# Buffer rings of the CIN pipeline: parity-aware slots, separate rings for the high and low halves, fewer product slots, reordered layer-2 units and gathers

A Trainium2 kernel in raw Bass, reviewed for correctness before it was run.

## The reference

~~~python
import numpy as np
import jax
import jax.numpy as jnp
def _softmax(x, axis=-1):
    return jax.nn.softmax(x, axis=axis)
def _gelu(x):
    return jax.nn.gelu(x, approximate=True)
def _silu(x):
    return jax.nn.silu(x)
def _sigmoid(x):
    return jax.nn.sigmoid(x)
def _layernorm(x, axis=-1, eps=1e-05):
    m = jnp.mean(x, axis=axis, keepdims=True)
    v = jnp.var(x, axis=axis, keepdims=True)
    return (x - m) / jnp.sqrt(v + eps)
def _scatter_add(tgt, idx, src, axis=0):
    return tgt.at[idx].add(src)
def _segment_sum(src, seg, n):
    return jax.ops.segment_sum(src, seg, n)
kernel_name = 'mk_dlrm_tower_d1_rec_r8_874bbb'
def setup_inputs(seed: int=0):
    np.random.seed(seed)
    _w = jnp.asarray
    def _rec_inputs():
        import jax
        import jax.numpy as jnp
        _tk = jax.random.key(seed)
        dense_ctx = jax.random.normal(jax.random.fold_in(_tk, 190), (512, 16), jnp.float32)
        ids = jnp.stack([jax.random.randint(jax.random.fold_in(_tk, 200 + f), (512,), 0, v, jnp.int32) for f, v in enumerate([1000, 1250, 12500, 125000, 125000, 1000, 125000, 1250, 1000, 125000, 1250, 12500, 125000, 1250, 12500, 125000, 125000, 1000, 1000, 1250, 1000, 12500, 1250, 1000, 1000, 125000, 1000, 1250, 12500, 12500, 1000, 125000, 1250, 1250, 1250, 125000, 1250, 1000, 1000])], axis=1)
        tbl_0 = 0.05 * jax.random.normal(jax.random.fold_in(_tk, 500 + 0), (1000, 16), jnp.float32)
        tbl_1 = 0.05 * jax.random.normal(jax.random.fold_in(_tk, 500 + 1), (1250, 16), jnp.float32)
        tbl_2 = 0.05 * jax.random.normal(jax.random.fold_in(_tk, 500 + 2), (12500, 16), jnp.float32)
        tbl_3 = 0.05 * jax.random.normal(jax.random.fold_in(_tk, 500 + 3), (125000, 16), jnp.float32)
        tbl_4 = 0.05 * jax.random.normal(jax.random.fold_in(_tk, 500 + 4), (125000, 16), jnp.float32)
        tbl_5 = 0.05 * jax.random.normal(jax.random.fold_in(_tk, 500 + 5), (1000, 16), jnp.float32)
        tbl_6 = 0.05 * jax.random.normal(jax.random.fold_in(_tk, 500 + 6), (125000, 16), jnp.float32)
        tbl_7 = 0.05 * jax.random.normal(jax.random.fold_in(_tk, 500 + 7), (1250, 16), jnp.float32)
        tbl_8 = 0.05 * jax.random.normal(jax.random.fold_in(_tk, 500 + 8), (1000, 16), jnp.float32)
        tbl_9 = 0.05 * jax.random.normal(jax.random.fold_in(_tk, 500 + 9), (125000, 16), jnp.float32)
        tbl_10 = 0.05 * jax.random.normal(jax.random.fold_in(_tk, 500 + 10), (1250, 16), jnp.float32)
        tbl_11 = 0.05 * jax.random.normal(jax.random.fold_in(_tk, 500 + 11), (12500, 16), jnp.float32)
        tbl_12 = 0.05 * jax.random.normal(jax.random.fold_in(_tk, 500 + 12), (125000, 16), jnp.float32)
        tbl_13 = 0.05 * jax.random.normal(jax.random.fold_in(_tk, 500 + 13), (1250, 16), jnp.float32)
        tbl_14 = 0.05 * jax.random.normal(jax.random.fold_in(_tk, 500 + 14), (12500, 16), jnp.float32)
        tbl_15 = 0.05 * jax.random.normal(jax.random.fold_in(_tk, 500 + 15), (125000, 16), jnp.float32)
        tbl_16 = 0.05 * jax.random.normal(jax.random.fold_in(_tk, 500 + 16), (125000, 16), jnp.float32)
        tbl_17 = 0.05 * jax.random.normal(jax.random.fold_in(_tk, 500 + 17), (1000, 16), jnp.float32)
        tbl_18 = 0.05 * jax.random.normal(jax.random.fold_in(_tk, 500 + 18), (1000, 16), jnp.float32)
        tbl_19 = 0.05 * jax.random.normal(jax.random.fold_in(_tk, 500 + 19), (1250, 16), jnp.float32)
        tbl_20 = 0.05 * jax.random.normal(jax.random.fold_in(_tk, 500 + 20), (1000, 16), jnp.float32)
        tbl_21 = 0.05 * jax.random.normal(jax.random.fold_in(_tk, 500 + 21), (12500, 16), jnp.float32)
        tbl_22 = 0.05 * jax.random.normal(jax.random.fold_in(_tk, 500 + 22), (1250, 16), jnp.float32)
        tbl_23 = 0.05 * jax.random.normal(jax.random.fold_in(_tk, 500 + 23), (1000, 16), jnp.float32)
        tbl_24 = 0.05 * jax.random.normal(jax.random.fold_in(_tk, 500 + 24), (1000, 16), jnp.float32)
        tbl_25 = 0.05 * jax.random.normal(jax.random.fold_in(_tk, 500 + 25), (125000, 16), jnp.float32)
        tbl_26 = 0.05 * jax.random.normal(jax.random.fold_in(_tk, 500 + 26), (1000, 16), jnp.float32)
        tbl_27 = 0.05 * jax.random.normal(jax.random.fold_in(_tk, 500 + 27), (1250, 16), jnp.float32)
        tbl_28 = 0.05 * jax.random.normal(jax.random.fold_in(_tk, 500 + 28), (12500, 16), jnp.float32)
        tbl_29 = 0.05 * jax.random.normal(jax.random.fold_in(_tk, 500 + 29), (12500, 16), jnp.float32)
        tbl_30 = 0.05 * jax.random.normal(jax.random.fold_in(_tk, 500 + 30), (1000, 16), jnp.float32)
        tbl_31 = 0.05 * jax.random.normal(jax.random.fold_in(_tk, 500 + 31), (125000, 16), jnp.float32)
        tbl_32 = 0.05 * jax.random.normal(jax.random.fold_in(_tk, 500 + 32), (1250, 16), jnp.float32)
        tbl_33 = 0.05 * jax.random.normal(jax.random.fold_in(_tk, 500 + 33), (1250, 16), jnp.float32)
        tbl_34 = 0.05 * jax.random.normal(jax.random.fold_in(_tk, 500 + 34), (1250, 16), jnp.float32)
        tbl_35 = 0.05 * jax.random.normal(jax.random.fold_in(_tk, 500 + 35), (125000, 16), jnp.float32)
        tbl_36 = 0.05 * jax.random.normal(jax.random.fold_in(_tk, 500 + 36), (1250, 16), jnp.float32)
        tbl_37 = 0.05 * jax.random.normal(jax.random.fold_in(_tk, 500 + 37), (1000, 16), jnp.float32)
        tbl_38 = 0.05 * jax.random.normal(jax.random.fold_in(_tk, 500 + 38), (1000, 16), jnp.float32)
        _rk = jax.random.fold_in(_tk, 7)
        W_top1 = 0.0606339 * jax.random.normal(jax.random.fold_in(_tk, 801), (272, 512), jnp.float32)
        W_top2 = 0.0441942 * jax.random.normal(jax.random.fold_in(_tk, 802), (512, 256), jnp.float32)
        W_top3 = 0.0625 * jax.random.normal(jax.random.fold_in(_tk, 803), (256, 1), jnp.float32)
        b_top1 = jnp.zeros((512,), jnp.float32)
        b_top2 = jnp.zeros((256,), jnp.float32)
        return (dense_ctx, ids, tbl_0, tbl_1, tbl_2, tbl_3, tbl_4, tbl_5, tbl_6, tbl_7, tbl_8, tbl_9, tbl_10, tbl_11, tbl_12, tbl_13, tbl_14, tbl_15, tbl_16, tbl_17, tbl_18, tbl_19, tbl_20, tbl_21, tbl_22, tbl_23, tbl_24, tbl_25, tbl_26, tbl_27, tbl_28, tbl_29, tbl_30, tbl_31, tbl_32, tbl_33, tbl_34, tbl_35, tbl_36, tbl_37, tbl_38, W_top1, b_top1, W_top2, b_top2, W_top3)
    dense_ctx, ids, tbl_0, tbl_1, tbl_2, tbl_3, tbl_4, tbl_5, tbl_6, tbl_7, tbl_8, tbl_9, tbl_10, tbl_11, tbl_12, tbl_13, tbl_14, tbl_15, tbl_16, tbl_17, tbl_18, tbl_19, tbl_20, tbl_21, tbl_22, tbl_23, tbl_24, tbl_25, tbl_26, tbl_27, tbl_28, tbl_29, tbl_30, tbl_31, tbl_32, tbl_33, tbl_34, tbl_35, tbl_36, tbl_37, tbl_38, W_top1, b_top1, W_top2, b_top2, W_top3 = _rec_inputs()
    def _L0_rec_setup():
        import jax, jax.numpy as jnp
        import numpy as np
        B, F, D = (1024, 39, 16)
        HIDDEN = [128, 128, 128]
        def _cin(x, Ws, bs):
            F0 = x.shape[1]
            h = x
            outs = []
            n = len(Ws)
            for i, (W, b) in enumerate(zip(Ws, bs)):
                L = W.shape[-1]
                Fk = h.shape[1]
                Wr = W.reshape(F0, Fk, L)
                z = jnp.einsum('bfd,bgd->bfgd', x, h)
                cur = jax.nn.relu(jnp.einsum('bfgd,fgl->bld', z, Wr) + b[None, :, None])
                if i != n - 1:
                    h = cur[:, :L // 2]
                    direct = cur[:, L // 2:]
                else:
                    direct = cur
                outs.append(direct)
            return jnp.concatenate(outs, axis=1).sum(-1)
        key = jax.random.key(seed)
        ks = jax.random.split(key, 8)
        x = jax.random.normal(ks[0], (B, F, D), dtype=jnp.float32)
        field_nums = [F]
        Ws, bs = ([], [])
        for i, L in enumerate(HIDDEN):
            fan_in = field_nums[0] * field_nums[-1]
            lim = np.sqrt(6.0 / fan_in)
            Ws.append(jax.random.uniform(ks[1 + i], (fan_in, L), jnp.float32, -lim, lim))
            bs.append(jnp.zeros((L,), jnp.float32))
            field_nums.append(L // 2)
        return {'x': x, 'W0': Ws[0], 'W1': Ws[1], 'W2': Ws[2], 'b0': bs[0], 'b1': bs[1], 'b2': bs[2]}
    _L0_rec_all = _L0_rec_setup()
    _L0_rec_in = {k: v for k, v in _L0_rec_all.items() if k in ('W0', 'W1', 'W2', 'b0', 'b1', 'b2')}
    del _L0_rec_all
    return {'dense_ctx': dense_ctx, 'ids': ids, 'tbl_0': tbl_0, 'tbl_1': tbl_1, 'tbl_2': tbl_2, 'tbl_3': tbl_3, 'tbl_4': tbl_4, 'tbl_5': tbl_5, 'tbl_6': tbl_6, 'tbl_7': tbl_7, 'tbl_8': tbl_8, 'tbl_9': tbl_9, 'tbl_10': tbl_10, 'tbl_11': tbl_11, 'tbl_12': tbl_12, 'tbl_13': tbl_13, 'tbl_14': tbl_14, 'tbl_15': tbl_15, 'tbl_16': tbl_16, 'tbl_17': tbl_17, 'tbl_18': tbl_18, 'tbl_19': tbl_19, 'tbl_20': tbl_20, 'tbl_21': tbl_21, 'tbl_22': tbl_22, 'tbl_23': tbl_23, 'tbl_24': tbl_24, 'tbl_25': tbl_25, 'tbl_26': tbl_26, 'tbl_27': tbl_27, 'tbl_28': tbl_28, 'tbl_29': tbl_29, 'tbl_30': tbl_30, 'tbl_31': tbl_31, 'tbl_32': tbl_32, 'tbl_33': tbl_33, 'tbl_34': tbl_34, 'tbl_35': tbl_35, 'tbl_36': tbl_36, 'tbl_37': tbl_37, 'tbl_38': tbl_38, 'W_top1': W_top1, 'b_top1': b_top1, 'W_top2': W_top2, 'b_top2': b_top2, 'W_top3': W_top3, 'L0_rec_W0': _L0_rec_in['W0'], 'L0_rec_W1': _L0_rec_in['W1'], 'L0_rec_W2': _L0_rec_in['W2'], 'L0_rec_b0': _L0_rec_in['b0'], 'L0_rec_b1': _L0_rec_in['b1'], 'L0_rec_b2': _L0_rec_in['b2']}
def reference(dense_ctx, ids, tbl_0, tbl_1, tbl_2, tbl_3, tbl_4, tbl_5, tbl_6, tbl_7, tbl_8, tbl_9, tbl_10, tbl_11, tbl_12, tbl_13, tbl_14, tbl_15, tbl_16, tbl_17, tbl_18, tbl_19, tbl_20, tbl_21, tbl_22, tbl_23, tbl_24, tbl_25, tbl_26, tbl_27, tbl_28, tbl_29, tbl_30, tbl_31, tbl_32, tbl_33, tbl_34, tbl_35, tbl_36, tbl_37, tbl_38, W_top1, b_top1, W_top2, b_top2, W_top3, L0_rec_W0, L0_rec_W1, L0_rec_W2, L0_rec_b0, L0_rec_b1, L0_rec_b2):
    import jax
    import jax.numpy as jnp
    def _L0_rec_ref(x, W0, W1, W2, b0, b1, b2):
        import jax, jax.numpy as jnp
        import numpy as np
        B, F, D = (1024, 39, 16)
        HIDDEN = [128, 128, 128]
        def _cin(x, Ws, bs):
            F0 = x.shape[1]
            h = x
            outs = []
            n = len(Ws)
            for i, (W, b) in enumerate(zip(Ws, bs)):
                L = W.shape[-1]
                Fk = h.shape[1]
                Wr = W.reshape(F0, Fk, L)
                z = jnp.einsum('bfd,bgd->bfgd', x, h)
                cur = jax.nn.relu(jnp.einsum('bfgd,fgl->bld', z, Wr) + b[None, :, None])
                if i != n - 1:
                    h = cur[:, :L // 2]
                    direct = cur[:, L // 2:]
                else:
                    direct = cur
                outs.append(direct)
            return jnp.concatenate(outs, axis=1).sum(-1)
        return _cin(x, [W0, W1, W2], [b0, b1, b2])
    e = jnp.stack([tbl_0[ids[:, 0]], tbl_1[ids[:, 1]], tbl_2[ids[:, 2]], tbl_3[ids[:, 3]], tbl_4[ids[:, 4]], tbl_5[ids[:, 5]], tbl_6[ids[:, 6]], tbl_7[ids[:, 7]], tbl_8[ids[:, 8]], tbl_9[ids[:, 9]], tbl_10[ids[:, 10]], tbl_11[ids[:, 11]], tbl_12[ids[:, 12]], tbl_13[ids[:, 13]], tbl_14[ids[:, 14]], tbl_15[ids[:, 15]], tbl_16[ids[:, 16]], tbl_17[ids[:, 17]], tbl_18[ids[:, 18]], tbl_19[ids[:, 19]], tbl_20[ids[:, 20]], tbl_21[ids[:, 21]], tbl_22[ids[:, 22]], tbl_23[ids[:, 23]], tbl_24[ids[:, 24]], tbl_25[ids[:, 25]], tbl_26[ids[:, 26]], tbl_27[ids[:, 27]], tbl_28[ids[:, 28]], tbl_29[ids[:, 29]], tbl_30[ids[:, 30]], tbl_31[ids[:, 31]], tbl_32[ids[:, 32]], tbl_33[ids[:, 33]], tbl_34[ids[:, 34]], tbl_35[ids[:, 35]], tbl_36[ids[:, 36]], tbl_37[ids[:, 37]], tbl_38[ids[:, 38]]], axis=1)
    z = _L0_rec_ref(e, L0_rec_W0, L0_rec_W1, L0_rec_W2, L0_rec_b0, L0_rec_b1, L0_rec_b2)
    z = z.reshape(z.shape[0], -1)
    h = jnp.concatenate([z, dense_ctx], axis=1)
    h = jnp.maximum(h @ W_top1 + b_top1, 0.0)
    h = jnp.maximum(h @ W_top2 + b_top2, 0.0)
    y = h @ W_top3
    return y
_drawn_inputs = setup_inputs
def setup_inputs(seed=0):
    import zlib
    import numpy as np
    out = dict(_drawn_inputs(seed))
    spreads = {'b_top1': (0.0, 2.0),
     'b_top2': (0.0, 2.0),
     'L0_rec_b0': (0.0, 0.325),
     'L0_rec_b1': (0.0, 0.448),
     'L0_rec_b2': (0.0, 0.8)}
    factors = {'tbl_0': 8.0,
     'tbl_1': 8.0,
     'tbl_2': 8.0,
     'tbl_3': 8.0,
     'tbl_4': 8.0,
     'tbl_5': 8.0,
     'tbl_6': 8.0,
     'tbl_7': 8.0,
     'tbl_8': 8.0,
     'tbl_9': 8.0,
     'tbl_10': 8.0,
     'tbl_11': 8.0,
     'tbl_12': 8.0,
     'tbl_13': 8.0,
     'tbl_14': 8.0,
     'tbl_15': 8.0,
     'tbl_16': 8.0,
     'tbl_17': 8.0,
     'tbl_18': 8.0,
     'tbl_19': 8.0,
     'tbl_20': 8.0,
     'tbl_21': 8.0,
     'tbl_22': 8.0,
     'tbl_23': 8.0,
     'tbl_24': 8.0,
     'tbl_25': 8.0,
     'tbl_26': 8.0,
     'tbl_27': 8.0,
     'tbl_28': 8.0,
     'tbl_29': 8.0,
     'tbl_30': 8.0,
     'tbl_31': 8.0,
     'tbl_32': 8.0,
     'tbl_33': 8.0,
     'tbl_34': 8.0,
     'tbl_35': 8.0,
     'tbl_36': 8.0,
     'tbl_37': 8.0,
     'tbl_38': 8.0,
     'L0_rec_W0': 8.0,
     'L0_rec_W1': 5.376,
     'L0_rec_W2': 4.767,
     'dense_ctx': 8.0}
    for name, (base, spread) in spreads.items():
        noise = np.random.default_rng([zlib.crc32(name.encode()), seed]).standard_normal(out[name].shape)
        drawn = base * np.exp(spread * noise) if base else spread * noise
        out[name] = jnp.asarray(drawn.astype(out[name].dtype))
    for name, factor in factors.items():
        out[name] = (out[name] * factor).astype(out[name].dtype)
    return out
~~~

## The kernel before

This version passed the check below.

~~~python
import concourse.bass as bass
from concourse import mybir
from contextlib import ExitStack
BATCH, FIELDS, DIM = 512, 39, 16
CHANNELS = 128
HIDDEN = CHANNELS // 2
DENSE, TOP1, TOP2 = 16, 512, 256
P = 128
CHUNK_B = 32
COLS = CHUNK_B * DIM
CHUNKS = BATCH // CHUNK_B
CHUNKS_PADDED = CHUNKS + 1
LANES = P // CHUNK_B
GATHERS = -(-FIELDS // LANES)
LAST_LANES = FIELDS - (GATHERS - 1) * LANES
DISTS = FIELDS // 2 + 1
PER_TILE = P // FIELDS
TILES0 = -(-DISTS // PER_TILE)
ROWS0 = PER_TILE * FIELDS
LAST_ROWS0 = (DISTS - (TILES0 - 1) * PER_TILE) * FIELDS
WRAP_GATHERS = 5
WRAP = WRAP_GATHERS * LANES
ROWS_X = FIELDS + WRAP
TILES = -(-FIELDS // 2)
UNIT = 2
KINDS = {1: "SNDSNSDSNN", 0: "SDSN", 2: "SNDSNSDSNN"}
AHEAD_OF_STEP = {1: 0, 0: 1, 2: -1}
class Unit:
    def __init__(self, layer, i, kind, place):
        tiles = TILES if layer else TILES0
        self.layer, self.kind, self.place = layer, kind, place
        self.t0, self.n = UNIT * i, min(UNIT, tiles - UNIT * i)
        self.first, self.last = i == 0, UNIT * (i + 1) >= tiles
        self.rows = P if layer else ROWS0
        self.split = kind in "SD"
UNITS = []
for _layer in (1, 0, 2):
    for _i, _kind in enumerate(KINDS[_layer]):
        UNITS.append(Unit(_layer, _i, _kind, len(UNITS)))
LAYER = {layer: [u for u in UNITS if u.layer == layer] for layer in (0, 1, 2)}
PRODUCT_SLOTS, Z_SLOTS, ZP_SLOTS, SPLIT_SLOTS = 4, 2, 1, 4
GATHERS_AFTER = [1] * 10
SUB_LAG = 2
LAG = {1: 5, 0: 5, 2: 5}
X_TO_PSUM = 2
class Ring:
    def __init__(self, kinds, slots):
        self.members = [u for u in UNITS if u.kind in kinds]
        self.per_step = len(self.members)
        self.index, self.freed_by = {}, {}
        newest = {}
        n = 0
        for step in range(-1, CHUNKS + 1):
            for k, u in enumerate(self.members):
                if not 0 <= step + AHEAD_OF_STEP[u.layer] < CHUNKS:
                    continue
                self.index[step, u.place] = n
                self.freed_by[step, u.place] = newest.get(k % slots, 0)
                n += 1
                newest[k % slots] = n
        self.slot = {u.place: k % slots for k, u in enumerate(self.members)}
    def _at(self, table, step, u):
        if isinstance(step, tuple):
            c, parity = step
            first = 2 + parity
            value = table[first, u.place]
            assert all(table[s, u.place] == value + (s - first) * self.per_step
                       for s in range(first, CHUNKS - 2, 2))
            return c * self.per_step + (value - first * self.per_step)
        return table[step, u.place]
    def done(self, step, u):
        return self._at(self.index, step, u) + 1
    def free(self, step, u):
        return self._at(self.freed_by, step, u)
PART = 2
FIELD_PARTS = len(LAYER[1]) // PART
WHOLE = Ring("N", PRODUCT_SLOTS)
Z = Ring("S", Z_SLOTS)
ZP = Ring("D", ZP_SLOTS)
SPLIT = Ring("SD", SPLIT_SLOTS)
F32 = mybir.dt.float32
F32R = mybir.dt.float32r
I32 = mybir.dt.int32
ALU = mybir.AluOpType
ACT = mybir.ActivationFunctionType
AX = mybir.AxisListType
class Step:
    def __init__(self, c, u, turn):
        self.c, self.u, self.turn = c, u, turn
        self.static = isinstance(c, int)
        self.key = c if self.static else (c, u)
    def before(self, n):
        return self.static and self.c < n
    def has(self, ahead):
        return not self.static or 0 <= self.c + ahead < CHUNKS
    def gathers(self):
        return not self.static or self.c + 3 < CHUNKS_PADDED
    def units(self, kinds="NSD"):
        return [u for u in UNITS if u.kind in kinds and self.has(AHEAD_OF_STEP[u.layer])]
def run_steps(engine, step):
    step(Step(0, 0, 0))
    step(Step(1, 1, 0))
    with engine.Fori(1, CHUNKS // 2 - 1) as i:
        step(Step(2 * i, 0, i))
        step(Step(2 * i + 1, 1, i))
    step(Step(CHUNKS - 2, 0, CHUNKS // 2 - 1))
    step(Step(CHUNKS - 1, 1, CHUNKS // 2 - 1))
    step(Step(CHUNKS, 0, CHUNKS // 2))
BEFORE = Step(-1, 1, 0)
def build(nc, ids, bases, table, w0a, w0b, w1, w2, cin_b, dense, wt1, wt2, wt3, bt1, bt2, out):
    ctx = ExitStack()
    with ctx:
        def sb(name, shape, dt=F32):
            return ctx.enter_context(nc.sbuf_tensor(name, shape, dt))
        def pb(name, shape):
            return ctx.enter_context(nc.psum_tensor(name, shape, F32))
        def sem(name):
            return ctx.enter_context(nc.semaphore(name))
        ids_sb = sb("ids_sb", [P, CHUNKS_PADDED * GATHERS], I32)
        bases_sb = sb("bases_sb", [P, CHUNKS_PADDED * GATHERS], I32)
        rows_all = sb("rows_all", [P, CHUNKS_PADDED * GATHERS], I32)
        rows_now = sb("rows_now", [P, 2, GATHERS], I32)
        looked_up = sb("looked_up", [P, 2, GATHERS, DIM])
        x_dram = nc.dram_tensor("x_scratch", (CHUNKS_PADDED * ROWS_X, COLS), F32, kind="Internal").ap()
        pair_x = sb("pair_x", [ROWS0, TILES0 + 1, COLS])
        field_x = sb("field_x", [P, 2, TILES, COLS])
        whole = sb("whole", [P, PRODUCT_SLOTS, UNIT, COLS])
        z = sb("z", [P, Z_SLOTS, UNIT, COLS])
        z_hi = sb("z_hi", [P, SPLIT_SLOTS, UNIT, COLS], F32R)
        z_lo = sb("z_lo", [P, SPLIT_SLOTS, UNIT, COLS], F32R)
        w_whole = sb("w_whole", [P, len(WHOLE.members), UNIT, CHANNELS])
        w_hi = sb("w_hi", [P, len(SPLIT.members), UNIT, CHANNELS], F32R)
        w_lo = sb("w_lo", [P, len(SPLIT.members), UNIT, CHANNELS], F32R)
        cin_b_sb = sb("cin_b_sb", [P, 3])
        direct01 = sb("direct01", [P, 2, COLS])
        direct2 = sb("direct2", [P, COLS])
        sums = sb("sums", [P, 2, BATCH])
        wt3_sb = sb("wt3_sb", [P, TOP2 // P])
        bt1_sb = sb("bt1_sb", [P, TOP1 // P])
        bt2_sb = sb("bt2_sb", [P, TOP2 // P])
        def reuse(parity, tile, rows, cols):
            n = -(-cols // COLS)
            flat = field_x[0:rows, parity, tile:tile + n].rearrange("p t c -> p (t c)")
            return flat[:, 0:cols], tile + n
        tile = 0
        staged = {}
        for layer, rows, tiles in ((1, P, TILES), (2, P, TILES), (0, ROWS0, TILES0), (3, ROWS0, TILES0)):
            v, tile = reuse(1, tile, rows, tiles * CHANNELS)
            staged[layer] = v.rearrange("p (t l) -> p t l", l=CHANNELS)
        w0b_staged = staged.pop(3)
        assert tile < TILES - 1
        v, tile = reuse(0, 0, P, 2 * TOP1)
        wt1_sb = v.rearrange("p (k n) -> p k n", n=TOP1)
        wt1d_sb, tile = reuse(0, tile, DENSE, TOP1)
        dense_sb, tile = reuse(0, tile, DENSE, BATCH)
        v, tile = reuse(0, tile, P, TOP1 // P * TOP2)
        wt2_sb = v.rearrange("p (k n) -> p k n", n=TOP2)
        v, tile = reuse(0, tile, P, TOP1 // P * BATCH)
        top1_sb = v.rearrange("p (k n) -> p k n", n=BATCH)
        v, tile = reuse(0, tile, P, TOP2 // P * BATCH)
        top2_sb = v.rearrange("p (k n) -> p k n", n=BATCH)
        y_sb, tile = reuse(0, tile, 1, BATCH)
        assert tile < TILES
        acc = [pb(f"acc{i}", [P, COLS]) for i in range(2)]
        x_psum = pb("x_psum", [P, COLS])
        hidden1 = pb("hidden1", [P, COLS])
        hidden2 = [pb(f"hidden2_{i}", [P, COLS]) for i in range(2)]
        zp = pb("zp", [P, ZP_SLOTS, UNIT, COLS])
        top1_acc = [zp[:, 0, 0], zp[:, 0, 1], hidden1[:], x_psum[:]]
        top2_acc = [acc[0][:], acc[1][:]]
        y_acc = hidden2[0][0:1]
        def acc_of(layer, s):
            if s is BEFORE:
                return acc[0]
            return acc[s.u if layer == 0 else 1 - s.u]
        pool_passed = sem("pool_passed")
        sp_passed = sem("sp_passed")
        rows_loaded = sem("rows_loaded")
        rows_added = sem("rows_added")
        rows_ready = sem("rows_ready")
        gathered = [sem("gathered0"), sem("gathered1")]
        x_stored = [sem("x_stored0"), sem("x_stored1")]
        pair_x_loaded = sem("pair_x_loaded")
        field_x_loaded = [[sem(f"field_x{u}_part{g}_loaded") for g in range(FIELD_PARTS)] for u in range(2)]
        pads_zeroed = sem("pads_zeroed")
        w_staged = [sem(f"w{layer}_staged") for layer in range(3)]
        w0_folded = sem("w0_folded")
        w_hi_ready = sem("w_hi_ready")
        w_lo_ready = sem("w_lo_ready")
        biases_loaded = sem("biases_loaded")
        top_loaded = sem("top_loaded")
        whole_ready = sem("whole_ready")
        whole_used = sem("whole_used")
        z_ready = sem("z_ready")
        z_split = sem("z_split")
        zp_ready = sem("zp_ready")
        zp_split = sem("zp_split")
        hi_ready = sem("hi_ready")
        split_used = sem("split_used")
        x_in_psum = sem("x_in_psum")
        hidden_ready = [sem("hidden1_ready"), sem("hidden2_ready")]
        drained = [sem(f"layer{layer}_drained") for layer in range(3)]
        summed01 = sem("summed01")
        summed2 = sem("summed2")
        top1_done = sem("top1_done")
        top1_ready = sem("top1_ready")
        top2_done = sem("top2_done")
        top2_ready = sem("top2_ready")
        y_done = sem("y_done")
        y_ready = sem("y_ready")
        y_stored = sem("y_stored")
        TOP_LOADS = 7
        STORE_INC = 16 * 2 * LANES
        HALVES = 2
        def before_step(s, unit):
            if s.static:
                return WHOLE.done(s.c - 1, unit)
            return WHOLE.done(s.key, unit) - WHOLE.per_step
        block = ctx.enter_context(nc.Block())
        @block.gpsimd
        def _(pool):
            pool.wait_ge(rows_loaded, 32)
            nc.gpsimd.tensor_tensor(rows_all[:], ids_sb[:], bases_sb[:], ALU.add).then_inc(rows_added, 1)
            pool.wait_ge(rows_added, 1)
            def take_rows(c, u, turn):
                if not (isinstance(c, int) and c < 2):
                    pool.wait_ge(x_stored[u], turn * STORE_INC)
                nc.gpsimd.tensor_copy(rows_now[:, u], rows_all[:, bass.ds(c * GATHERS, GATHERS)]
                                      ).then_inc(rows_ready, 1)
                pool.wait_ge(rows_ready, c + 1)
            def gather(u, j):
                n = P if j < GATHERS - 1 else LAST_LANES * CHUNK_B
                pool.indirect_dma_start(
                    looked_up[0:n, u, j], None, table,
                    bass.IndirectOffsetOnAxis(ap=rows_now[0:n, u, j:j + 1], axis=0),
                ).then_inc(gathered[u], 16)
            def low_part(s, unit):
                pool.wait_ge(hi_ready, SPLIT.done(s.key, unit))
                at, slot = slice(0, unit.rows), SPLIT.slot[unit.place]
                nc.gpsimd.tensor_tensor(
                    z_lo[at, slot, 0:unit.n], z[at, Z.slot[unit.place], 0:unit.n],
                    z_hi[at, slot, 0:unit.n].bitcast(F32), ALU.subtract).then_inc(z_split, 1)
            for c in range(3):
                take_rows(c, c % 2, c // 2)
                for j in range(GATHERS):
                    gather(c % 2, j)
            for unit in LAYER[0]:
                if unit.kind == "S":
                    low_part(BEFORE, unit)
            def step(s):
                if s.gathers():
                    take_rows(s.c + 3, 1 - s.u, s.turn + 1 + s.u)
                j = 0
                for k, unit in enumerate(s.units("S")):
                    low_part(s, unit)
                    if s.gathers():
                        for _ in range(GATHERS_AFTER[k]):
                            gather(1 - s.u, j)
                            j += 1
                while s.gathers() and j < GATHERS:
                    gather(1 - s.u, j)
                    j += 1
            run_steps(pool, step)
        @block.sync
        def _(sp):
            def wait_counted(s, semaphore, value):
                sp.wait_ge(semaphore, value)
                if not s.static:
                    sp.sem_inc(sp_passed, 1)
            def store_x(s, c, u, turn):
                wait_counted(s, gathered[u], (turn + 1) * 16 * GATHERS)
                for first_row, gathers in ((0, GATHERS), (FIELDS, WRAP_GATHERS)):
                    for lane in range(LANES):
                        n = gathers - (gathers == GATHERS and lane >= LAST_LANES)
                        dst = bass.AP(x_dram.tensor, (c * ROWS_X + first_row + lane) * COLS,
                                      [[DIM, CHUNK_B], [LANES * COLS, n], [1, DIM]])
                        sp.dma_start(dst, looked_up[lane * CHUNK_B:(lane + 1) * CHUNK_B, u, 0:n, :]
                                     ).then_inc(x_stored[u], 16)
            def load_pair_x(s, c, u, turn):
                wait_counted(s, x_stored[u], (turn + 1) * STORE_INC)
                for i in range(PER_TILE):
                    src = bass.AP(x_dram.tensor, c * ROWS_X * COLS, [[COLS, FIELDS], [1, COLS]])
                    sp.dma_start(pair_x[i * FIELDS:(i + 1) * FIELDS, TILES0], src
                                 ).then_inc(pair_x_loaded, 16)
                for i in range(PER_TILE):
                    src = bass.AP(x_dram.tensor, (c * ROWS_X + i) * COLS,
                                  [[COLS, FIELDS], [PER_TILE * COLS, TILES0], [1, COLS]])
                    sp.dma_start(pair_x[i * FIELDS:(i + 1) * FIELDS, 0:TILES0], src
                                 ).then_inc(pair_x_loaded, 16)
            def load_field_x(c, u, part):
                t0 = part * PART * UNIT
                for half in range(HALVES):
                    n = min(t0 + PART * UNIT, (FIELDS + 1 - half) // 2) - t0
                    src = bass.AP(x_dram.tensor, (c * ROWS_X + 2 * t0 + half) * COLS,
                                  [[0, HIDDEN], [2 * COLS, n], [1, COLS]])
                    sp.dma_start(field_x[half * HIDDEN:(half + 1) * HIDDEN, u, t0:t0 + n], src
                                 ).then_inc(field_x_loaded[u][part], 16)
            def load_top():
                for dst, src in ((wt1_sb, wt1[0:2 * P].rearrange("(k p) n -> p k n", p=P)),
                                 (wt1d_sb, wt1[2 * P:2 * P + DENSE]), (dense_sb, dense),
                                 (wt2_sb, wt2.rearrange("(k p) n -> p k n", p=P)),
                                 (wt3_sb[:], wt3), (bt1_sb[:], bt1), (bt2_sb[:], bt2)):
                    sp.dma_start(dst, src).then_inc(top_loaded, 16)
            store_x(BEFORE, 0, 0, 0)
            load_pair_x(BEFORE, 0, 0, 0)
            for part in range(FIELD_PARTS):
                load_field_x(0, 0, part)
            store_x(BEFORE, 1, 1, 0)
            sp.wait_ge(whole_ready, WHOLE.done(-1, LAYER[0][-1]))
            load_pair_x(BEFORE, 1, 1, 0)
            store_x(BEFORE, 2, 0, 1)
            def step(s):
                if s.has(2):
                    wait_counted(s, whole_ready, WHOLE.done(s.key, LAYER[0][-1]))
                    load_pair_x(s, s.c + 2, s.u, s.turn + 1)
                if s.before(1):
                    sp.wait_ge(w_hi_ready, 3)
                    sp.wait_ge(w_lo_ready, 3)
                for part in range(FIELD_PARTS):
                    if s.has(-1):
                        unit = LAYER[2][(part + 1) * PART - 1]
                        ring, made = {"N": (WHOLE, whole_ready), "S": (Z, z_ready),
                                      "D": (ZP, zp_ready)}[unit.kind]
                        wait_counted(s, made, ring.done(s.key, unit))
                    if s.has(1):
                        load_field_x(s.c + 1, 1 - s.u, part)
                if s.static and s.c == CHUNKS - 1:
                    load_top()
                if s.gathers():
                    store_x(s, s.c + 3, 1 - s.u, s.turn + 1 + s.u)
            run_steps(sp, step)
            assert CHUNKS_PADDED % 2 == 1
            sp.wait_ge(x_stored[0], (CHUNKS_PADDED + 1) // 2 * STORE_INC)
            sp.wait_ge(y_ready, 1)
            sp.dma_start(out.rearrange("b o -> o b"), y_sb).then_inc(y_stored, 16)
            sp.wait_ge(y_stored, 16)
        @block.scalar
        def _(act):
            act.dma_start(ids_sb[:], ids).then_inc(rows_loaded, 16)
            act.dma_start(bases_sb[:], bases).then_inc(rows_loaded, 16)
            act.dma_start(staged[0], w0a).then_inc(w_staged[0], 16)
            act.dma_start(w0b_staged, w0b).then_inc(w_staged[0], 16)
            act.dma_start(cin_b_sb[:], cin_b).then_inc(biases_loaded, 16)
            for layer, w in ((1, w1), (2, w2)):
                full = (TILES - 1) * P
                act.dma_start(staged[layer][:, 0:TILES - 1], w[0:full].rearrange("(t p) l -> p t l", p=P)
                              ).then_inc(w_staged[layer], 16)
                act.dma_start(staged[layer][0:HIDDEN, TILES - 1], w[full:full + HIDDEN]
                              ).then_inc(w_staged[layer], 16)
            act.wait_ge(biases_loaded, 16)
            act.wait_ge(pads_zeroed, 4)
            for layer in range(3):
                if layer == 0:
                    act.wait_ge(w0_folded, 1)
                else:
                    act.wait_ge(w_staged[layer], 32)
                for unit in LAYER[layer]:
                    src = staged[layer][0:unit.rows, unit.t0:unit.t0 + unit.n]
                    ring, dst = (SPLIT, w_hi) if unit.split else (WHOLE, w_whole)
                    k = ring.members.index(unit)
                    done = nc.scalar.activation(dst[0:unit.rows, k, 0:unit.n], src, ACT.Copy)
                done.then_inc(w_hi_ready, 1)
            def relu(dst, src, bias):
                return nc.scalar.activation(dst, src, ACT.Relu, bias=bias)
            def x_to_psum(c, products_made):
                act.wait_ge(pair_x_loaded, (c + 1) * 2 * PER_TILE * 16)
                if products_made is not None:
                    act.wait_ge(whole_ready, products_made)
                nc.scalar.activation(x_psum[0:ROWS0], pair_x[:, TILES0], ACT.Copy).then_inc(x_in_psum, 1)
            def high_part(s, unit):
                if unit.split:
                    at, slot = slice(0, unit.rows), SPLIT.slot[unit.place]
                    if SPLIT.freed_by.get((s.c, unit.place), 1) if s.static else True:
                        act.wait_ge(split_used, SPLIT.free(s.key, unit))
                    if unit.kind == "S":
                        act.wait_ge(z_ready, Z.done(s.key, unit))
                        src = z[at, Z.slot[unit.place], 0:unit.n]
                    else:
                        act.wait_ge(zp_ready, ZP.done(s.key, unit))
                        src = zp[at, ZP.slot[unit.place], 0:unit.n]
                    nc.scalar.activation(z_hi[at, slot, 0:unit.n], src, ACT.Copy).then_inc(hi_ready, 1)
            def to_hidden(layer, dst, src):
                lo = slice(0, HIDDEN)
                relu(dst[lo], src[lo], cin_b_sb[lo, layer:layer + 1])
                relu(dst[HIDDEN:P], src[lo], cin_b_sb[lo, layer:layer + 1]).then_inc(hidden_ready[layer], 1)
            def to_direct(layer, dst, src):
                hi = slice(HIDDEN, P)
                relu(dst, src[hi], cin_b_sb[hi, layer:layer + 1]).then_inc(drained[layer], 1)
            def finish_layer0(s, c, u):
                act.wait_ge(whole_used, WHOLE.done(s.key, LAYER[0][-1]))
                src = acc_of(0, s)
                to_hidden(0, hidden1, src)
                if not (isinstance(c, int) and c < 2):
                    act.wait_ge(summed01, c - 1)
                to_direct(0, direct01[0:HIDDEN, u], src)
            def finish_layer1(s):
                act.wait_ge(whole_used, WHOLE.done(s.key, LAYER[1][-1]))
                src = acc_of(1, s)
                to_hidden(1, hidden2[s.u], src)
                to_direct(1, direct01[HIDDEN:P, s.u], src)
            def finish_layer2(value, c, src):
                act.wait_ge(whole_used, value)
                if not (isinstance(c, int) and c < 1):
                    act.wait_ge(summed2, c)
                relu(direct2[:], src[:], cin_b_sb[:, 2:3]).then_inc(drained[2], 1)
            x_to_psum(0, None)
            for unit in LAYER[0]:
                high_part(BEFORE, unit)
            finish_layer0(BEFORE, 0, 0)
            def step(s):
                later = {}
                def at(place, what):
                    later.setdefault(place, []).append(what)
                units = s.units()
                last_place = units[-1].place
                if s.has(1):
                    at(X_TO_PSUM, lambda: x_to_psum(s.c + 1, before_step(s, LAYER[0][-1])))
                if s.has(-2):
                    at(LAG[2] - 1, lambda: finish_layer2(before_step(s, LAYER[2][-1]), s.c - 2, acc[s.u]))
                if s.has(0):
                    at(min(last_place, LAYER[1][-1].place + LAG[1]), lambda: finish_layer1(s))
                if s.has(1):
                    at(min(last_place, LAYER[0][-1].place + LAG[0]), lambda: finish_layer0(s, s.c + 1, 1 - s.u))
                for place in range(len(UNITS)):
                    for unit in units:
                        if unit.place == place:
                            high_part(s, unit)
                    for what in later.get(place, []):
                        what()
            run_steps(act, step)
            finish_layer2(WHOLE.done(CHUNKS, LAYER[2][-1]), CHUNKS - 1, acc[1])
            act.wait_ge(top_loaded, TOP_LOADS * 16)
            for m in range(TOP1 // P):
                act.wait_ge(top1_done, m + 1)
                relu(top1_sb[:, m], top1_acc[m], bt1_sb[:, m:m + 1]).then_inc(top1_ready, 1)
            for m in range(TOP2 // P):
                act.wait_ge(top2_done, m + 1)
                relu(top2_sb[:, m], top2_acc[m], bt2_sb[:, m:m + 1]).then_inc(top2_ready, 1)
            act.wait_ge(y_done, 1)
            nc.scalar.activation(y_sb, y_acc, ACT.Copy).then_inc(y_ready, 1)
        @block.vector
        def _(dve):
            upper = slice(HIDDEN, P)
            for u in range(2):
                nc.vector.memset(field_x[upper, u, TILES - 1], 0.0).then_inc(pads_zeroed, 1)
            for layer in (1, 2):
                nc.vector.memset(staged[layer][upper, TILES - 1], 0.0).then_inc(pads_zeroed, 1)
            dve.wait_ge(pads_zeroed, 4)
            dve.wait_ge(w_staged[0], 32)
            nc.vector.tensor_tensor(staged[0], staged[0], w0b_staged, ALU.add).then_inc(w0_folded, 1)
            for layer in range(3):
                dve.wait_ge(w_hi_ready, layer + 1)
                for unit in LAYER[layer]:
                    if unit.split:
                        at, k = slice(0, unit.rows), SPLIT.members.index(unit)
                        done = nc.vector.tensor_tensor(
                            w_lo[at, k, 0:unit.n], staged[layer][at, unit.t0:unit.t0 + unit.n],
                            w_hi[at, k, 0:unit.n].bitcast(F32), ALU.subtract)
                done.then_inc(w_lo_ready, 1)
            def product(s, unit):
                at, n, tiles = slice(0, unit.rows), unit.n, slice(unit.t0, unit.t0 + unit.n)
                ring, buffer, ready, freed = {
                    "N": (WHOLE, whole, whole_ready, whole_used),
                    "S": (Z, z, z_ready, z_split),
                    "D": (ZP, zp, zp_ready, zp_split)}[unit.kind]
                dst = buffer[at, ring.slot[unit.place], 0:n]
                if not s.static or ring.freed_by[s.c, unit.place]:
                    dve.wait_ge(freed, ring.free(s.key, unit))
                if unit.layer == 0:
                    x, h = pair_x[:, tiles], x_psum[0:ROWS0]
                elif unit.layer == 1:
                    x, h = field_x[:, s.u, tiles], hidden1[:]
                else:
                    x, h = field_x[:, 1 - s.u, tiles], hidden2[1 - s.u][:]
                h = h.unsqueeze(1).to_broadcast([unit.rows, n, COLS])
                nc.vector.tensor_tensor(dst, x, h, ALU.mult).then_inc(ready, 1)
            def low_part(s, unit):
                dve.wait_ge(hi_ready, SPLIT.done(s.key, unit))
                at, slot = slice(0, unit.rows), SPLIT.slot[unit.place]
                nc.vector.tensor_tensor(
                    z_lo[at, slot, 0:unit.n], zp[at, ZP.slot[unit.place], 0:unit.n],
                    z_hi[at, slot, 0:unit.n].bitcast(F32), ALU.subtract).then_inc(zp_split, 1)
            def sum_components(k, c, src, done, value, summed):
                dve.wait_ge(done, value)
                nc.vector.tensor_reduce(
                    out=sums[:, k, bass.ds(c * CHUNK_B, CHUNK_B)],
                    in_=src.rearrange("p (b d) -> p b d", d=DIM),
                    axis=AX.X, op=ALU.add).then_inc(summed, 1)
            def products(s, units):
                waiting = []
                for unit in units:
                    if unit.first and unit.layer == 0:
                        dve.wait_ge(x_in_psum, s.c + 2)
                    if unit.first and unit.layer == 1:
                        dve.wait_ge(hidden_ready[0], s.c + 1)
                    if unit.first and unit.layer == 2:
                        dve.wait_ge(hidden_ready[1], s.c)
                    part, within = divmod(unit.t0 // UNIT, PART)
                    if unit.layer == 1 and within == 0:
                        dve.wait_ge(field_x_loaded[s.u][part], (s.turn + 1) * HALVES * 16)
                    if unit.kind == "D":
                        assert not waiting, "zp has one slot"
                    product(s, unit)
                    if unit.kind == "D":
                        waiting.append(unit)
                    if waiting and (waiting[0].place <= unit.place - SUB_LAG or unit is units[-1]):
                        low_part(s, waiting.pop(0))
                    if unit.place == LAG[2] + 1 and s.has(-2):
                        sum_components(1, s.c - 2, direct2[:], drained[2], s.c - 1, summed2)
                    if unit.place == LAYER[1][-1].place + LAG[1] + 1 and s.has(0):
                        sum_components(0, s.c, direct01[:, s.u], drained[1], s.c + 1, summed01)
            products(BEFORE, LAYER[0])
            def step(s):
                products(s, s.units())
                if s.static and s.c == 0:
                    sum_components(0, 0, direct01[:, 0], drained[1], 1, summed01)
                if s.static and s.c == CHUNKS:
                    sum_components(1, CHUNKS - 2, direct2[:], drained[2], CHUNKS - 1, summed2)
            run_steps(dve, step)
            sum_components(1, CHUNKS - 1, direct2[:], drained[2], CHUNKS, summed2)
        @block.tensor
        def _(pe):
            def contract(s, unit):
                at = slice(0, unit.rows)
                dst = acc_of(unit.layer, s)[:]
                def passes(w, v, tiles, start, stop):
                    for k in tiles:
                        done = nc.tensor.matmul(dst, w[at, k], v[at, k], start=start and k == 0,
                                                stop=stop and k == unit.n - 1)
                    return done
                if unit.kind == "N":
                    pe.wait_ge(whole_ready, WHOLE.done(s.key, unit))
                    w = w_whole[:, WHOLE.members.index(unit)]
                    passes(w, whole[:, WHOLE.slot[unit.place]], range(unit.n), unit.first, unit.last
                           ).then_inc(whole_used, 1)
                    return
                k, slot = SPLIT.members.index(unit), SPLIT.slot[unit.place]
                pe.wait_ge(hi_ready, SPLIT.done(s.key, unit))
                passes(w_hi[:, k], z_hi[:, slot], range(unit.n), unit.first, False)
                passes(w_lo[:, k], z_hi[:, slot], range(unit.n), False, False)
                if unit.kind == "S":
                    pe.wait_ge(z_split, Z.done(s.key, unit))
                else:
                    pe.wait_ge(zp_split, ZP.done(s.key, unit))
                passes(w_hi[:, k], z_lo[:, slot], range(unit.n), False, False).then_inc(split_used, 1)
            pe.wait_ge(w_lo_ready, 1)
            for unit in LAYER[0]:
                contract(BEFORE, unit)
            pe.wait_ge(w_lo_ready, 3)
            def step(s):
                for unit in s.units():
                    if unit.first:
                        if unit.layer == 1:
                            pe.wait_ge(drained[0], s.c + 1)
                        elif unit.layer == 2:
                            pe.wait_ge(drained[1], s.c + 1 if s.has(0) else s.c)
                        elif s.has(-2):
                            pe.wait_ge(drained[2], s.c - 1)
                    contract(s, unit)
            run_steps(pe, step)
            pe.wait_ge(top_loaded, TOP_LOADS * 16)
            pe.wait_ge(summed01, CHUNKS)
            pe.wait_ge(whole_ready, WHOLE.done(CHUNKS, LAYER[2][-1]))
            for m in range(TOP1 // P):
                cols = slice(m * P, (m + 1) * P)
                nc.tensor.matmul(top1_acc[m], wt1_sb[:, 0, cols], sums[:, 0], start=True, stop=False)
                nc.tensor.matmul(top1_acc[m], wt1d_sb[:, cols], dense_sb, start=False, stop=False)
            pe.wait_ge(summed2, CHUNKS)
            for m in range(TOP1 // P):
                cols = slice(m * P, (m + 1) * P)
                nc.tensor.matmul(top1_acc[m], wt1_sb[:, 1, cols], sums[:, 1], start=False, stop=True
                                 ).then_inc(top1_done, 1)
            for m in range(TOP2 // P):
                cols = slice(m * P, (m + 1) * P)
                for k in range(TOP1 // P):
                    pe.wait_ge(top1_ready, k + 1)
                    done = nc.tensor.matmul(top2_acc[m], wt2_sb[:, k, cols], top1_sb[:, k],
                                            start=(k == 0), stop=(k == TOP1 // P - 1))
                done.then_inc(top2_done, 1)
            for k in range(TOP2 // P):
                pe.wait_ge(top2_ready, k + 1)
                done = nc.tensor.matmul(y_acc, wt3_sb[:, k:k + 1], top2_sb[:, k],
                                        start=(k == 0), stop=(k == TOP2 // P - 1))
            done.then_inc(y_done, 1)
def kernel(**inputs):
    import numpy as np
    import concourse.bacc as bacc
    from concourse import mybir
    from concourse.bass_utils import run_bass_kernel_spmd as run
    def laid(a):
        return np.ascontiguousarray(a)
    a = {k: np.asarray(v) for k, v in inputs.items()}
    tables = [a[f"tbl_{f}"] for f in range(FIELDS)]
    starts = np.concatenate([[0], np.cumsum([t.shape[0] for t in tables])])[:FIELDS]
    def spread(per_row):
        padded = np.zeros((CHUNKS_PADDED * CHUNK_B, GATHERS * LANES), np.int32)
        padded[:BATCH, :FIELDS] = per_row
        v = padded.reshape(CHUNKS_PADDED, CHUNK_B, GATHERS, LANES).transpose(3, 1, 0, 2)
        return laid(v.reshape(P, CHUNKS_PADDED * GATHERS))
    f = np.arange(FIELDS)
    w0 = a["L0_rec_W0"].reshape(FIELDS, FIELDS, CHANNELS)
    w0a = np.zeros((TILES0, PER_TILE, FIELDS, CHANNELS), w0.dtype)
    w0b = np.zeros_like(w0a)
    for k in range(DISTS):
        w0a[k // PER_TILE, k % PER_TILE] = w0[f, (f + k) % FIELDS]
        if k:
            w0b[k // PER_TILE, k % PER_TILE] = w0[(f + k) % FIELDS, f]
    arrays = {
        "ids": spread(a["ids"]),
        "bases": spread(np.broadcast_to(starts.astype(np.int32), (BATCH, FIELDS))),
        "table": np.concatenate(tables, axis=0),
        "w0a": laid(w0a.reshape(TILES0, ROWS0, CHANNELS).transpose(1, 0, 2)),
        "w0b": laid(w0b.reshape(TILES0, ROWS0, CHANNELS).transpose(1, 0, 2)),
        "w1": laid(a["L0_rec_W1"]),
        "w2": laid(a["L0_rec_W2"]),
        "cin_b": laid(np.stack([a["L0_rec_b0"], a["L0_rec_b1"], a["L0_rec_b2"]], axis=1)),
        "dense": laid(a["dense_ctx"].T),
        "wt1": laid(a["W_top1"]),
        "wt2": laid(a["W_top2"]),
        "wt3": laid(a["W_top3"].reshape(TOP2 // P, P).T),
        "bt1": laid(a["b_top1"].reshape(TOP1 // P, P).T),
        "bt2": laid(a["b_top2"].reshape(TOP2 // P, P).T),
    }
    nc = bacc.Bacc("TRN2", target_bir_lowering=False, num_devices=1)
    args = [nc.dram_tensor(f"in_{n}", v.shape, mybir.dt.from_np(v.dtype), kind="ExternalInput").ap()
            for n, v in arrays.items()]
    out = nc.dram_tensor("out_y", (BATCH, 1), mybir.dt.float32, kind="ExternalOutput").ap()
    build(nc, *args, out)
    r = run(nc, [{f"in_{n}": v for n, v in arrays.items()}], core_ids=[0])
    return r.results[0]["out_y"]
~~~

## The change

The change reduces on-chip buffering by splitting the shared `SPLIT` ring into a four-slot `HI` ring for `z_hi` and a three-slot `LO` ring for `z_lo`, and by cutting `whole` from four slots to three. Slots now follow the step's parity, so that a ring whose member count is not a multiple of its slots keeps rotating from an even step into the next odd one. The writer of each low half waits for its own slot to be freed. Layer 2 now opens with a whole fp32 unit, and the gathers are spread to suit the new order.

~~~diff
--- before.py
+++ after.py
@@ -22,9 +22,9 @@
 WRAP = WRAP_GATHERS * LANES
 ROWS_X = FIELDS + WRAP
 TILES = -(-FIELDS // 2)
 UNIT = 2
-KINDS = {1: "SNDSNSDSNN", 0: "SDSN", 2: "SNDSNSDSNN"}
+KINDS = {1: "SNDSNSDSNN", 0: "SDSN", 2: "NSDSNSDSNN"}
 AHEAD_OF_STEP = {1: 0, 0: 1, 2: -1}
 class Unit:
     def __init__(self, layer, i, kind, place):
         tiles = TILES if layer else TILES0
@@ -37,29 +37,33 @@
 for _layer in (1, 0, 2):
     for _i, _kind in enumerate(KINDS[_layer]):
         UNITS.append(Unit(_layer, _i, _kind, len(UNITS)))
 LAYER = {layer: [u for u in UNITS if u.layer == layer] for layer in (0, 1, 2)}
-PRODUCT_SLOTS, Z_SLOTS, ZP_SLOTS, SPLIT_SLOTS = 4, 2, 1, 4
-GATHERS_AFTER = [1] * 10
+PRODUCT_SLOTS, Z_SLOTS, ZP_SLOTS, HI_SLOTS, LO_SLOTS = 3, 2, 1, 4, 3
+GATHERS_AFTER = [1, 1, 1, 2, 1, 1, 0, 1, 1, 1]
 SUB_LAG = 2
 LAG = {1: 5, 0: 5, 2: 5}
 X_TO_PSUM = 2
 class Ring:
     def __init__(self, kinds, slots):
         self.members = [u for u in UNITS if u.kind in kinds]
-        self.per_step = len(self.members)
+        self.per_step, self.slots = len(self.members), slots
         self.index, self.freed_by = {}, {}
         newest = {}
         n = 0
         for step in range(-1, CHUNKS + 1):
             for k, u in enumerate(self.members):
                 if not 0 <= step + AHEAD_OF_STEP[u.layer] < CHUNKS:
                     continue
                 self.index[step, u.place] = n
-                self.freed_by[step, u.place] = newest.get(k % slots, 0)
+                slot = self._slot(step % 2, k)
+                self.freed_by[step, u.place] = newest.get(slot, 0)
                 n += 1
-                newest[k % slots] = n
-        self.slot = {u.place: k % slots for k, u in enumerate(self.members)}
+                newest[slot] = n
+    def _slot(self, parity, k):
+        return (parity * self.per_step + k) % self.slots
+    def slot(self, s, u):
+        return self._slot(s.u, self.members.index(u))
     def _at(self, table, step, u):
         if isinstance(step, tuple):
             c, parity = step
             first = 2 + parity
@@ -71,14 +75,17 @@
     def done(self, step, u):
         return self._at(self.index, step, u) + 1
     def free(self, step, u):
         return self._at(self.freed_by, step, u)
+    def must_wait(self, s, u):
+        return not s.static or self.free(s.c, u) > 0
 PART = 2
 FIELD_PARTS = len(LAYER[1]) // PART
 WHOLE = Ring("N", PRODUCT_SLOTS)
 Z = Ring("S", Z_SLOTS)
 ZP = Ring("D", ZP_SLOTS)
-SPLIT = Ring("SD", SPLIT_SLOTS)
+HI = Ring("SD", HI_SLOTS)
+LO = Ring("SD", LO_SLOTS)
 F32 = mybir.dt.float32
 F32R = mybir.dt.float32r
 I32 = mybir.dt.int32
 ALU = mybir.AluOpType
@@ -125,13 +132,13 @@
         pair_x = sb("pair_x", [ROWS0, TILES0 + 1, COLS])
         field_x = sb("field_x", [P, 2, TILES, COLS])
         whole = sb("whole", [P, PRODUCT_SLOTS, UNIT, COLS])
         z = sb("z", [P, Z_SLOTS, UNIT, COLS])
-        z_hi = sb("z_hi", [P, SPLIT_SLOTS, UNIT, COLS], F32R)
-        z_lo = sb("z_lo", [P, SPLIT_SLOTS, UNIT, COLS], F32R)
+        z_hi = sb("z_hi", [P, HI_SLOTS, UNIT, COLS], F32R)
+        z_lo = sb("z_lo", [P, LO_SLOTS, UNIT, COLS], F32R)
         w_whole = sb("w_whole", [P, len(WHOLE.members), UNIT, CHANNELS])
-        w_hi = sb("w_hi", [P, len(SPLIT.members), UNIT, CHANNELS], F32R)
-        w_lo = sb("w_lo", [P, len(SPLIT.members), UNIT, CHANNELS], F32R)
+        w_hi = sb("w_hi", [P, len(HI.members), UNIT, CHANNELS], F32R)
+        w_lo = sb("w_lo", [P, len(HI.members), UNIT, CHANNELS], F32R)
         cin_b_sb = sb("cin_b_sb", [P, 3])
         direct01 = sb("direct01", [P, 2, COLS])
         direct2 = sb("direct2", [P, COLS])
         sums = sb("sums", [P, 2, BATCH])
@@ -234,13 +241,15 @@
                     looked_up[0:n, u, j], None, table,
                     bass.IndirectOffsetOnAxis(ap=rows_now[0:n, u, j:j + 1], axis=0),
                 ).then_inc(gathered[u], 16)
             def low_part(s, unit):
-                pool.wait_ge(hi_ready, SPLIT.done(s.key, unit))
-                at, slot = slice(0, unit.rows), SPLIT.slot[unit.place]
+                pool.wait_ge(hi_ready, HI.done(s.key, unit))
+                if LO.must_wait(s, unit):
+                    pool.wait_ge(split_used, LO.free(s.key, unit))
+                at = slice(0, unit.rows)
                 nc.gpsimd.tensor_tensor(
-                    z_lo[at, slot, 0:unit.n], z[at, Z.slot[unit.place], 0:unit.n],
-                    z_hi[at, slot, 0:unit.n].bitcast(F32), ALU.subtract).then_inc(z_split, 1)
+                    z_lo[at, LO.slot(s, unit), 0:unit.n], z[at, Z.slot(s, unit), 0:unit.n],
+                    z_hi[at, HI.slot(s, unit), 0:unit.n].bitcast(F32), ALU.subtract).then_inc(z_split, 1)
             for c in range(3):
                 take_rows(c, c % 2, c // 2)
                 for j in range(GATHERS):
                     gather(c % 2, j)
@@ -355,9 +364,9 @@
                 else:
                     act.wait_ge(w_staged[layer], 32)
                 for unit in LAYER[layer]:
                     src = staged[layer][0:unit.rows, unit.t0:unit.t0 + unit.n]
-                    ring, dst = (SPLIT, w_hi) if unit.split else (WHOLE, w_whole)
+                    ring, dst = (HI, w_hi) if unit.split else (WHOLE, w_whole)
                     k = ring.members.index(unit)
                     done = nc.scalar.activation(dst[0:unit.rows, k, 0:unit.n], src, ACT.Copy)
                 done.then_inc(w_hi_ready, 1)
             def relu(dst, src, bias):
@@ -368,17 +377,17 @@
                     act.wait_ge(whole_ready, products_made)
                 nc.scalar.activation(x_psum[0:ROWS0], pair_x[:, TILES0], ACT.Copy).then_inc(x_in_psum, 1)
             def high_part(s, unit):
                 if unit.split:
-                    at, slot = slice(0, unit.rows), SPLIT.slot[unit.place]
-                    if SPLIT.freed_by.get((s.c, unit.place), 1) if s.static else True:
-                        act.wait_ge(split_used, SPLIT.free(s.key, unit))
+                    at, slot = slice(0, unit.rows), HI.slot(s, unit)
+                    if HI.must_wait(s, unit):
+                        act.wait_ge(split_used, HI.free(s.key, unit))
                     if unit.kind == "S":
                         act.wait_ge(z_ready, Z.done(s.key, unit))
-                        src = z[at, Z.slot[unit.place], 0:unit.n]
+                        src = z[at, Z.slot(s, unit), 0:unit.n]
                     else:
                         act.wait_ge(zp_ready, ZP.done(s.key, unit))
-                        src = zp[at, ZP.slot[unit.place], 0:unit.n]
+                        src = zp[at, ZP.slot(s, unit), 0:unit.n]
                     nc.scalar.activation(z_hi[at, slot, 0:unit.n], src, ACT.Copy).then_inc(hi_ready, 1)
             def to_hidden(layer, dst, src):
                 lo = slice(0, HIDDEN)
                 relu(dst[lo], src[lo], cin_b_sb[lo, layer:layer + 1])
@@ -451,9 +460,9 @@
             for layer in range(3):
                 dve.wait_ge(w_hi_ready, layer + 1)
                 for unit in LAYER[layer]:
                     if unit.split:
-                        at, k = slice(0, unit.rows), SPLIT.members.index(unit)
+                        at, k = slice(0, unit.rows), HI.members.index(unit)
                         done = nc.vector.tensor_tensor(
                             w_lo[at, k, 0:unit.n], staged[layer][at, unit.t0:unit.t0 + unit.n],
                             w_hi[at, k, 0:unit.n].bitcast(F32), ALU.subtract)
                 done.then_inc(w_lo_ready, 1)
@@ -462,10 +471,10 @@
                 ring, buffer, ready, freed = {
                     "N": (WHOLE, whole, whole_ready, whole_used),
                     "S": (Z, z, z_ready, z_split),
                     "D": (ZP, zp, zp_ready, zp_split)}[unit.kind]
-                dst = buffer[at, ring.slot[unit.place], 0:n]
-                if not s.static or ring.freed_by[s.c, unit.place]:
+                dst = buffer[at, ring.slot(s, unit), 0:n]
+                if ring.must_wait(s, unit):
                     dve.wait_ge(freed, ring.free(s.key, unit))
                 if unit.layer == 0:
                     x, h = pair_x[:, tiles], x_psum[0:ROWS0]
                 elif unit.layer == 1:
@@ -474,13 +483,15 @@
                     x, h = field_x[:, 1 - s.u, tiles], hidden2[1 - s.u][:]
                 h = h.unsqueeze(1).to_broadcast([unit.rows, n, COLS])
                 nc.vector.tensor_tensor(dst, x, h, ALU.mult).then_inc(ready, 1)
             def low_part(s, unit):
-                dve.wait_ge(hi_ready, SPLIT.done(s.key, unit))
-                at, slot = slice(0, unit.rows), SPLIT.slot[unit.place]
+                dve.wait_ge(hi_ready, HI.done(s.key, unit))
+                if LO.must_wait(s, unit):
+                    dve.wait_ge(split_used, LO.free(s.key, unit))
+                at = slice(0, unit.rows)
                 nc.vector.tensor_tensor(
-                    z_lo[at, slot, 0:unit.n], zp[at, ZP.slot[unit.place], 0:unit.n],
-                    z_hi[at, slot, 0:unit.n].bitcast(F32), ALU.subtract).then_inc(zp_split, 1)
+                    z_lo[at, LO.slot(s, unit), 0:unit.n], zp[at, ZP.slot(s, unit), 0:unit.n],
+                    z_hi[at, HI.slot(s, unit), 0:unit.n].bitcast(F32), ALU.subtract).then_inc(zp_split, 1)
             def sum_components(k, c, src, done, value, summed):
                 dve.wait_ge(done, value)
                 nc.vector.tensor_reduce(
                     out=sums[:, k, bass.ds(c * CHUNK_B, CHUNK_B)],
@@ -530,20 +541,20 @@
                     return done
                 if unit.kind == "N":
                     pe.wait_ge(whole_ready, WHOLE.done(s.key, unit))
                     w = w_whole[:, WHOLE.members.index(unit)]
-                    passes(w, whole[:, WHOLE.slot[unit.place]], range(unit.n), unit.first, unit.last
+                    passes(w, whole[:, WHOLE.slot(s, unit)], range(unit.n), unit.first, unit.last
                            ).then_inc(whole_used, 1)
                     return
-                k, slot = SPLIT.members.index(unit), SPLIT.slot[unit.place]
-                pe.wait_ge(hi_ready, SPLIT.done(s.key, unit))
-                passes(w_hi[:, k], z_hi[:, slot], range(unit.n), unit.first, False)
-                passes(w_lo[:, k], z_hi[:, slot], range(unit.n), False, False)
+                k, hi, lo = HI.members.index(unit), HI.slot(s, unit), LO.slot(s, unit)
+                pe.wait_ge(hi_ready, HI.done(s.key, unit))
+                passes(w_hi[:, k], z_hi[:, hi], range(unit.n), unit.first, False)
+                passes(w_lo[:, k], z_hi[:, hi], range(unit.n), False, False)
                 if unit.kind == "S":
                     pe.wait_ge(z_split, Z.done(s.key, unit))
                 else:
                     pe.wait_ge(zp_split, ZP.done(s.key, unit))
-                passes(w_hi[:, k], z_lo[:, slot], range(unit.n), False, False).then_inc(split_used, 1)
+                passes(w_hi[:, k], z_lo[:, lo], range(unit.n), False, False).then_inc(split_used, 1)
             pe.wait_ge(w_lo_ready, 1)
             for unit in LAYER[0]:
                 contract(BEFORE, unit)
             pe.wait_ge(w_lo_ready, 3)
~~~

## The check

The check is the build for the chip, then a run in the instruction-level simulator with its race detector on. The run must end, and the outputs must be finite and agree with the reference within bounds. The ways it can end:

A. it passes
B. a data race: two accesses to the same memory (SBUF, PSUM or DRAM) that nothing orders, a PSUM bank conflict among them
C. a semaphore race: a wait that different increments can meet, or an increment or clear that is not ordered with a wait and can change what the wait sees
D. deadlock or hang: instructions wait on each other for ever, whether the build finds the cycle, the simulator stops, or the run times out
E. NaN or inf turns up in an output or on the way
F. wrong values: finite, but they differ from the reference by more than the check allows
G. a read of memory that was never written or still holds another tile's data, or an access out of bounds
H. the build refuses the kernel: no space, an operand or instruction that the hardware rules do not allow, or a check of the builder such as low-precision accumulation
I. the chip stops the program with an error

## The review, before the run

**Ring arithmetic.** The rings now hold `WHOLE` 9 members per step, `Z` 10, `ZP` 5, and `HI` and `LO` 15 each. The table uses `step % 2` and the code uses `s.u`. They agree for every step, `BEFORE` included, because Python gives -1 % 2 = 1 and `BEFORE` has u = 1. `WHOLE`, `Z`, `ZP` and `LO` have slot counts that divide their member counts, so parity changes nothing there.

`HI` is the odd one, since 30 % 4 = 2. Odd steps end on slots 2, 3, 0, 1 (k = 11..14) and even steps begin at 0, 1, 2, 3. The reuse distances at that boundary are therefore 2, 2, 6, 6. `freed_by` takes `newest.get(slot, 0)`, the real last user, so it needs no uniform distance. Step 1 already holds all 24 units, so the loop's steps 2..13 are periodic and the assertion in `_at` holds.

**z_hi.** ACT writes it after `split_used` reaches `HI.free`. PE increments `split_used` on the last pass, after waiting on `z_split` or `zp_split`. One wait therefore covers PE's reads and the Pool or DVE read in `low_part`.

**z_lo.** With three slots against four, the old wait in `high_part` no longer protects it. Both `low_part` functions now carry `wait_ge(split_used, LO.free(s.key, unit))`. `HI` and `LO` have the same members, so both count in PE's `split_used` order. A slot that passes between Pool and DVE is ordered through PE.

**whole, z, zp.** Three `whole` slots wait on `whole_used` of the N unit three places back. `z` and `zp` are freed by `z_split` and `zp_split` as before.

**Deadlock, the place deserving the least trust.**
- ACT's `high_part` for place 0 of an even step waits for PE at place 20 of the step before, and place 2 waits for place 21. PE needs only earlier work there: DVE subtracts place 20 after product 22, and Pool subtracts place 21 in order.
- In step 15, with no layer 0, place 15 takes slot 0 from place 7. ACT has already waited for PE at place 9 in `finish_layer1`.
- In step 16, place 15 takes slot 1 from place 21 of step 15. ACT's `finish_layer2` has already waited for place 23 of that step.
- DVE holds a D unit across N products 4, 8, 13, 18 and 22. In a full step these wait for PE at places 22 and 23 of the previous step, then 4, 9 and 13. None needs the D unit being held.
- Product 23 waits for PE at 14, which needs `drained[1]`. ACT supplies that at its place 14, where `high_part` is now empty.
- The new DVE wait in `low_part` looks three split units back, and everything PE needs for that unit was issued earlier.

**Layer 2 reorder.** The first unit is N, and `passes(..., unit.first, unit.last)` gives start=True on its first matmul. Every layer still ends in N, so `whole_used` still marks a finished layer. SP's part 0 now waits on `z_ready` for the S at place 15. DVE runs place 14 before it, the same in-order reliance as the earlier parts had. Weight indices follow `members.index` in both preparation and contraction.

**Gathers.** `GATHERS_AFTER` sums to 10 = `GATHERS`, and there are ten S units in a full step. Step 0 has six S units and issues seven gathers, then the `while` finishes. No j reaches 10.

**End of run.** PE reuses `zp` after the last `whole_ready`. DVE subtracts place 20 before product 23, so that is ordered.

**Other checks.** SBUF use falls. PSUM stays at eight banks. No `SPLIT` or old `.slot[...]` reference remains. Partial units write and read the same `0:unit.n`. The three-pass split and its accuracy are unchanged. Two register-valued waits in a row are new in Pool's `low_part`, but ACT's `high_part` already does the same.

Chances: A 89%, B 3%, C 1%, D 3%, E 0.5%, F 1%, G 0.5%, H 2%, I 0%.

Forecast: A

## The result

The version passed the check.

## Why

The run passed, and the version before it passed the same check. No run with a part left out is shown, so each slip below is reasoned from the code and marked "not run".

**One function places every slot.** Producers and consumers now call `slot(self, s, u)`, and the table that builds `freed_by` uses the same `_slot`. The table passes `step % 2` and the code passes `s.u`. These agree in every step, and in `BEFORE`, where -1 % 2 is 1. Only `HI` depends on parity, because 15 members leave a remainder over four slots. A consumer left on `k % slots` would have read another unit's half in odd steps (not run).

**Loop values.** At the odd-to-even boundary the `HI` reuse distances are 2, 2, 6, 6, and then 4. Step 1 already runs all 24 units, so the table repeats every two steps from step 2. The assertion in `_at` checks this when the kernel is built, using the increment of 2 × 15.

**z_lo.** A unit's `z_hi` slot was usually last used four split units earlier, while its `z_lo` slot was used three earlier. The wait in `high_part` therefore does not cover `z_lo`. Both `low_part` functions add `wait_ge(split_used, LO.free(s.key, unit))`, and PE increments `split_used` on the last pass over `z_lo`. Without that wait, Pool or DVE could overwrite a low half that PE is still reading (not run).

**whole.** `dve.wait_ge(freed, ring.free(s.key, unit))` takes the real last user from the table. In steps 2 to 14 this is the third N unit back. In steps 0 and 1 place 4 waits for place 13 of the step before, two N units back, and PE reaches that without the D unit DVE then holds. In step 15 layer 0 is absent, and place 14 (slot 2) waits for place 8, two N units back. In step 16 place 14 waits for place 23 of step 15, the N unit directly before it. DVE holds no D unit at place 14 of steps 15 and 16, so PE can finish.

**Progress.** Take place 14 in a full step. On PE, place 14 follows place 13 and waits for `drained[1]`. On ACT, `finish_layer1` comes after the split units up to place 12 and before place 15. It waits only for PE at place 9, so PE at 14 is released. DVE's product 23, which needs the slot of place 14, can then run. With `LAG[1]` at 11, `high_part` of place 20 would come before `finish_layer1` on ACT. It would wait for PE at place 15, which stands behind place 14, and the two would block each other (not run).

**Layer 2 order.** The opening N unit still starts a fresh accumulation through `start=start and k == 0`, with `unit.first` passed in. SP's part 0 now waits on `z_ready` of place 15. Product 14 also read those tiles and precedes product 15 on DVE.

**Gathers.** `GATHERS_AFTER` sums to 10 over ten S units. A sum of 11 would have asked for index 10 in a ten-entry dimension (not run).

The pass does not settle how much margin each wait has, the error size within the bounds, or whether the change is faster.

## On a chip

A simulator pass leaves speed open: the new Pool wait on `split_used` stands in front of gathers on the same queue, and nothing shown times it. The reload of part 0 of `field_x` also relies on `z_ready` of place 15 implying that product 14 has finished reading. The Trainium skill's page "TensorE: Matmul & The Clock Gate" calls the VectorE queue strict FIFO, but no run on a chip is shown.

## The review in hindsight

The forecast was right. The deciding step was to treat `z_lo` separately: "With three slots against four, the old wait in `high_part` no longer protects it", closed by the new `LO.free` waits. The second was working out the `HI` distances at the parity boundary and in the thin steps 15 and 16.

One statement was too broad: "Three `whole` slots wait on `whole_used` of the N unit three places back." That holds in steps 2 to 14. In step 1, which is full but follows a step without layer 2, places 1 and 4 wait two N units back. With layer 0 absent in step 15, place 14 waits two N units back, and in step 16 it waits for the one directly before, place 23 of step 15. The review counted the thin steps for `HI` but not for `WHOLE`. The conclusion survives because `freed_by` records the true last user and PE reaches that user without any D unit that DVE then holds.

## What to carry to other kernels

When one ring is split into two with different depths, check that each buffer has its own wait: a wait sized for the deeper ring does not protect the shallower one. When slots rotate across steps, use one slot function for the release table, the writers and the readers, and count the first and last steps, where some members are missing, and the steps that follow them, since reuse distances can shrink there. For a reordered sequence, list in code order what each engine still holds at every new wait.
